# A change to a kernel

A Trainium2 kernel in raw Bass. Each change is traced through the code before it is run; then its result is given, and at the end why.

## The inputs

The reference program's inputs, by name, type and shape:

~~~text
x: float32 [6250, 96]
src: int32 [200000]
dst: int32 [200000]
edge_attr_17: float32 [200000, 17]
edge_attr_32: float32 [200000, 32]
L0_gnn_W: float32 [96, 96]
L0_gnn_b: float32 [96]
L1_gnn_mW1: float32 [128, 96]
L1_gnn_mb1: float32 [96]
L1_gnn_mW2: float32 [96, 96]
L1_gnn_mb2: float32 [96]
L1_gnn_gW1: float32 [128, 96]
L1_gnn_gb1: float32 [96]
L1_gnn_gW2: float32 [96, 1]
L1_gnn_gb2: float32 [1]
L1_gnn_uW1: float32 [192, 96]
L1_gnn_ub1: float32 [96]
L1_gnn_uW2: float32 [96, 96]
L1_gnn_ub2: float32 [96]
L1_gnn_ln_g: float32 [96]
L1_gnn_ln_b: float32 [96]
L2_gnn_W1: float32 [96, 17]
L2_gnn_b1: float32 [96]
L2_gnn_W2: float32 [96, 96]
L2_gnn_b2: float32 [96]
L2_gnn_Ws: float32 [96, 96]
L2_gnn_bs: float32 [96]
L2_gnn_Wn: float32 [96, 96]
L2_gnn_bn: float32 [96]
L3_gnn_W_in: float32 [96, 96]
L3_gnn_b_in: float32 [96]
L3_gnn_gcn_W: float32 [3, 96, 96]
L3_gnn_gcn_b: float32 [3, 96]
L3_gnn_W_out: float32 [96, 96]
L3_gnn_b_out: float32 [96]
~~~

## The kernel

This version passes the check below. Parts that the changes do not touch are left out, as marked.

~~~python
import numpy as np
import concourse.bass as bass
from concourse import mybir
# ... lines 4 to 9 stand in the diff
SP, PE, DVE, POOL, ACTE = (mybir.EngineType.SP, mybir.EngineType.PE, mybir.EngineType.DVE,
                           mybir.EngineType.Pool, mybir.EngineType.Activation)
P = 128
N, D, E = 6250, 96, 200000
EA, EB = 32, 17
NB = -(-N // P)
NP = NB * P
FULL = N // P
REST = N - FULL * P
SC = 16
COLS = -(-(-(-E // P)) // SC) * SC
LAST = E - (P - 1) * COLS
PADDED = COLS * P
ROWS = PADDED + P
assert 0 < LAST <= COLS and LAST % SC == 0
G = 4
GPI = 6
# ... lines 27 to 33 stand in the diff
class Signal:
    def __init__(self, ctx, nc, name):
        self.sem = ctx.enter_context(nc.semaphore(name))
        self.n = 0
def chain(eng, sig, ins):
    ins.then_inc(sig.sem, 1)
    sig.n += 1
    eng.wait_ge(sig.sem, sig.n)
def turns(eng, stages):
    def place(i, s, lag):
        q = i * GPI + (s - lag)
        if isinstance(i, int) and not 0 <= q < Q:
            return None
        return q, i if s >= lag else i - 1, (s - lag) % GPI
    def turn(i):
        for s in range(GPI):
            for work, *lags in stages:
                places = [place(i, s, lag) for lag in lags]
                if len(places) > 1 and any(places):
                    work(*places)
                elif places[0]:
                    work(*places[0])
    turn(0)
    with eng.Fori(1, Q // GPI) as i:
        turn(i)
    turn(Q // GPI)
    turn(Q // GPI + 1)
def wait_past(eng, sem, base, q):
    if isinstance(q, int) and q <= 0:
        return
    eng.wait_ge(sem, base + q)
def graph_kernel(nc, x_in, src_in, dst_in, e17, e32, w):
    out_h = w["out"]
    top = ExitStack()
    with top:
        def sem(name):
            return Signal(top, nc, name)
        def sbuf(name, shape, dt=F32, ctx=top):
            return ctx.enter_context(nc.sbuf_tensor(name, shape, dt))
        pairs_h = nc.dram_tensor("sorted_pairs", (ROWS, 2), I32, kind="Internal").ap()
        attr_a_h = nc.dram_tensor("sorted_attr_32", (ROWS, EA), F32, kind="Internal").ap()
        attr_b_h = nc.dram_tensor("sorted_attr_17", (ROWS, EB), F32, kind="Internal").ap()
        tab_h = nc.dram_tensor("node_rows", (NP, D), F32, kind="Internal").ap()
        tab2_h = nc.dram_tensor("node_rows_wide", (NP, 2 * D), F32, kind="Internal").ap()
# ... lines 78 to 90 left out
        iota = sbuf("iota", [P, P])
        ident = sbuf("ident", [P, P])
        s_sum = sbuf("s_sum", [P, NB])
        s_var = sbuf("s_var", [P, NB])
# ... lines 95 to 102 stand in the diff
        half_gb2 = sbuf("half_gb2", [P, 1])
        u1x = sbuf("u1x", [D, D])
        u1a = sbuf("u1a", [D, D])
# ... lines 106 to 109 left out
        w17 = sbuf("w17", [KB, D])
# ... lines 111 to 119 left out
        made = sem("made")
        vec = sem("vec")
# ... lines 122 to 125 left out
        columns = sem("columns")
# ... lines 127 to 130 left out
        copied = sem("copied")
# ... lines 132 to 148 left out
        idx_ready = [sem(f"idx_ready{k}") for k in range(GPI)]
        attr_ready = [sem(f"attr_ready{k}") for k in range(GPI)]
        gather_go = sem("gather_go")
        passed_t = sem("passed_t")
        passed_v = sem("passed_v")
        gathered = [sem(f"gathered{k}") for k in range(GPI)]
# ... lines 155 to 159 left out
        attrT = sem("attrT")
        attrT_kept = sem("attrT_kept")
        edge_mm = sem("edge_mm")
        edge_used = sem("edge_used")
        edge_act = sem("edge_act")
# ... lines 165 to 168 left out
        def dyn(start, n):
            return bass.ds(start, n)
        sort_ctx = ExitStack()
        with sort_ctx:
            def tmp(name, shape, dt=F32):
                return sbuf(name, shape, dt, sort_ctx)
            dst_i = tmp("dst_i", [P, COLS], I32)
            src_i = tmp("src_i", [P, COLS], I32)
            pairs = tmp("pairs", [P, COLS, 2], I32)
            next_i = tmp("next_i", [P, 1], I32)
            next_f = tmp("next_f", [P, 1])
# ... lines 180 to 185 stand in the diff
            pos = tmp("pos", [P, COLS])
            count = tmp("count", [P, NB])
            before = tmp("before", [P, P])
# ... lines 189 to 206 left out
            HC = SC // 2
            st_a = tmp("st_a", [P, 2, HC, EA])
            st_b = tmp("st_b", [P, 2, HC, EB])
# ... lines 210 to 217 stand in the diff
            ps_ctx = sort_ctx.enter_context(nc.psum_tensor("ps_sort", [P, 8, 512], F32))
            ps = ps_ctx
            with nc.Block("sort") as block:
                @block.sync
                def _(sp):
                    sp.wait_ge(vec.sem, 3)
                    for t, a in ((dst_i, dst_in), (src_i, src_in)):
                        lanes = a[0:(P - 1) * COLS].rearrange("(p j) -> p j", j=COLS)
                        last = a[(P - 1) * COLS:E].rearrange("(p j) -> p j", p=1)
                        sp.dma_start(t[0:96, :], lanes[0:96, :]).then_inc(loaded.sem, 16)
                        sp.dma_start(t[96:P - 1, :], lanes[96:P - 1, :]).then_inc(loaded.sem, 16)
                        sp.dma_start(t[P - 1:P, 0:LAST], last).then_inc(loaded.sem, 16)
                        if t is dst_i:
                            sp.dma_start(next_i[0:P - 2, :], lanes[1:P - 1, 0:1], allow_slow_non_contiguous=True).then_inc(loaded.sem, 16)
                            sp.dma_start(next_i[P - 2:P - 1, :], last[:, 0:1]).then_inc(loaded.sem, 16)
                    sp.wait_ge(rest.sem, 2)
                    sp.dma_start(pairs_h[PADDED:ROWS, :], no_pair[:, :]).then_inc(tails.sem, 16)
                    sp.dma_start(attr_a_h[PADDED:ROWS, :], zeros[:, 0:EA]).then_inc(tails.sem, 16)
                    sp.dma_start(attr_b_h[PADDED:ROWS, :], zeros[:, 0:EB]).then_inc(tails.sem, 16)
# ... lines 237 to 251 stand in the diff
                        (u1x[:, :], w["L1_gnn_uW1"][0:D, :]), (u1a[:, :], w["L1_gnn_uW1"][D:2 * D, :]),
                        (ub1[:, :], w["L1_gnn_ub1"]),
                        (u2[0:D, :], w["L1_gnn_uW2"]), (u2[D:D + 1, :], w["L1_gnn_ub2"]),
                        (lng[:, :], w["L1_gnn_ln_g"].to_broadcast([P, D])),
                        (lnb[:, :], w["L1_gnn_ln_b"].to_broadcast([P, D])),
                        (w17[0:EB, :], w["L2_gnn_W1"]), (w17[EB:KB, :], w["L2_gnn_b1"]),
                        (w2w[0:D, :], w["L2_gnn_W2"]), (w2w[D:D + 1, :], w["L2_gnn_b2"]),
                        (wsT[0:D, :], w["L2_gnn_Ws"]), (wsT[D:D + 1, :], w["L2_gnn_bs"]),
                        (bn_row[D:D + 1, :], w["L2_gnn_bn"]), (wnT[:, :], w["L2_gnn_Wn"]),
                        (winT[0:D, :], w["L3_gnn_W_in"]), (winT[D:D + 1, :], w["L3_gnn_b_in"]),
                        (gcnT[:, :, :], w["L3_gnn_gcn_W"]),
# ... lines 263 to 268 stand in the diff
                    stored.n = 16 * len(loads)
                @block.gpsimd
                def _(g):
                    g.iota(iota[:, :], [[1, P]], base=0, channel_multiplier=0,
                           allow_small_or_imprecise_dtypes=True).then_inc(made.sem, 1)
                    g.iota(tile_no[:, :], [[1, T]], base=0, channel_multiplier=0,
                           allow_small_or_imprecise_dtypes=True).then_inc(made.sem, 1)
                    g.iota(row_f[:, :], [[P, T]], base=0, channel_multiplier=0,
                           allow_small_or_imprecise_dtypes=True).then_inc(made.sem, 1)
                    g.memset(ident[:, :], 0.0).then_inc(made.sem, 1)
                    g.memset(ones_p[:, :], 1.0).then_inc(made.sem, 1)
                    g.memset(before[:, :], 1.0).then_inc(made.sem, 1)
                    g.wait_ge(made.sem, 6)
                    g.affine_select(out=ident[:, :], in_=ident[:, :], compare_op=ALU.not_equal, fill=1.0,
                                    base=0, pattern=[[-1, P]], channel_multiplier=1).then_inc(made.sem, 1)
                    g.affine_select(out=before[:, :], in_=before[:, :], compare_op=ALU.is_gt, fill=0.0,
                                    base=0, pattern=[[1, P]], channel_multiplier=-1).then_inc(made.sem, 1)
                    g.memset(block_w[:, :], float(P)).then_inc(made.sem, 1)
                MADE = 9
                @block.vector
                def _(v):
                    chain(v, vec, v.memset(dst_i[:, :], NP - 1))
# ... lines 291 to 296 stand in the diff
                    v.memset(no_pair[:, 1:2], 2 * NP).then_inc(rest.sem, 1)
                    chain(v, vec, v.memset(w0[D:D + 1, D:D + 1], 1.0))
                    chain(v, vec, v.memset(ones_c[:, :], 1.0))
                    chain(v, vec, v.memset(st_a[:, :, :, :], 0.0))
                    chain(v, vec, v.memset(st_b[:, :, :, :], 0.0))
# ... lines 302 to 307 stand in the diff
                    chain(v, vec, v.tensor_copy(pairs[:, :, 1], dst_i[:, :]))
                    chain(v, vec, v.tensor_tensor(mask[:, 0:COLS - 1], blk_f[:, 0:COLS - 1], blk_f[:, 1:COLS],
                                                  ALU.is_gt))
                    chain(v, vec, v.tensor_tensor(mask[:, COLS - 1:COLS], blk_f[:, COLS - 1:COLS], next_f[:, :],
                                                  ALU.is_gt))
                    chain(v, vec, v.reduce_sum(bad[:, :], mask[:, :], AX.X))
# ... lines 314 to 320 stand in the diff
                    v.wait_ge(vec.sem, vec.n)
                    chain(v, counted, v.tensor_copy(bad[:, :], bad[:, :]))
# ... lines 323 to 356 left out
                def _(pe):
                    pe.wait_ge(made.sem, MADE)
# ... lines 359 to 364 left out
                    for c in range(4):
                        last = pe.matmul(ps[:, 2 + c, 0:PC], block_w[:, :], tile_no[:, c * PC:(c + 1) * PC],
                                         start=True, stop=True)
                    last.then_inc(columns.sem, 1)
                    pe.wait_ge(columns.sem, 2)
                    for c in range(4):
# ... lines 371 to 383 stand in the diff
                        skip_runtime_bounds_check_because="a count of at most one")[1][0] == 1
                def both(eng, body):
# ... lines 386 to 391 left out
                def _(sp):
                    def load(i, k, last):
# ... lines 394 to 396 left out
                        for st, rows, flat in ((st_a, a_rows, e32), (st_b, b_rows, e17)):
                            sp.dma_start(st[0:96, k], rows[0:96, dyn(col, HC), :]).then_inc(stage_in[k].sem, 16)
                            sp.dma_start(st[96:P - 1, k],
                                         rows[96:P - 1, dyn(col, HC), :]).then_inc(stage_in[k].sem, 16)
                            if last:
                                sp.dma_start(st[P - 1:P, k].rearrange("p j c -> p (j c)"),
                                             flat[dyn(col + (P - 1) * COLS, HC), :]
                                             .rearrange("(o j) c -> o (j c)", o=1)).then_inc(stage_in[k].sem, 16)
                            else:
                                sp.sem_inc(stage_in[k].sem, 16)
# ... lines 407 to 415 left out
                    with sp.Else():
                        sp.dma_start(pairs_h[0:PADDED, :].rearrange("(p j) c -> p (j c)", j=COLS),
# ... lines 418 to 420 left out
                def _(a):
                    with a.If(is_unsorted(ACTE)):
                        a.sem_inc(copied.sem, 16 * COPIES)
                    with a.Else():
                        for to, of, c in ((attr_a_h, e32, EA), (attr_b_h, e17, EB)):
                            a.dma_start(to[0:E, :].rearrange("(p j) c -> p (j c)", p=1600),
# ... lines 427 to 433 stand in the diff
                        n0 = n_if = vec.n
                        with v.Fori(0, NB) as b:
                            v.tensor_scalar(mask[:, :], blk_f[:, :], iota[:, dyn(b, 1)], None,
                                            ALU.is_equal).then_inc(vec.sem, 1)
                            v.wait_ge(vec.sem, n0 + b * 3 + 1)
                            v.tensor_tensor_scan(rank[:, :], ones_c[:, :], mask[:, :], offs[:, dyn(b, 1)],
                                                 ALU.mult, ALU.add).then_inc(vec.sem, 1)
                            v.wait_ge(vec.sem, n0 + b * 3 + 2)
                            v.sem_inc(passed_v.sem, 1)
                            v.copy_predicated(pos[:, :], mask[:, :].bitcast(I32), rank[:, :]).then_inc(vec.sem, 1)
# ... lines 444 to 447 left out
                        chain(v, vec, v.tensor_copy(blk_i[:, :], pos[:, :]))
                        def body(i, k):
                            cols = dyn(i * SC + k * HC, HC)
# ... lines 451 to 453 left out
                            v.tensor_copy(pos_ring[:, k, :], blk_i[:, cols]).then_inc(placed.sem, 1)
                        both(v, body)
                    with v.Else():
                        v.sem_inc(vec.sem, vec.n - n_if)
                @block.gpsimd
                def _(g):
                    with g.If(is_unsorted(POOL)):
                        def body(i, k):
                            g.wait_ge(placed.sem, i * 2 + k + 1)
                            g.wait_ge(stage_in[k].sem, (i + 1) * 96)
                            g.sem_inc(scatter_go.sem, 1)
                            for j in range(HC):
                                for a, (to, of) in enumerate(((pairs_h, pair_ring), (attr_a_h, st_a),
                                                              (attr_b_h, st_b))):
                                    g.indirect_dma_start(
                                        out=to, out_offset=bass.IndirectOffsetOnAxis(ap=pos_ring[:, k, j:j + 1], axis=0),
                                        in_=of[:, k, j, :], in_offset=None).then_inc(scattered[k][a].sem, 16)
# ... lines 471 to 474 left out
                    with g.Else():
                        g.sem_inc(scatter_go.sem, 1)
        hT = sbuf("hT", [D + 1, NP])
# ... lines 478 to 482 left out
        with nc.Block("ones") as block:
            @block.gpsimd
            def _(g):
                g.memset(hT[D:D + 1, :], 1.0).then_inc(made.sem, 1)
                g.memset(uT[D:D + 1, :], 1.0).then_inc(made.sem, 1)
# ... lines 488 to 516 left out
        def norm_relu(table):
            with nc.Block() as block, nc.sbuf_tensor(nc_name("sq"), [P, NB, D], F32) as sq:
# ... lines 519 to 523 left out
                def _(g):
                    g.memset(accT[:, :], 0.0).then_inc(made.sem, 1)
# ... lines 526 to 536 left out
        def transpose_nodes(src, dstT):
            with nc.psum_tensor(nc_name("psT"), [P, 2, 4, P], F32) as ps, nc.Block() as block:
# ... lines 539 to 541 left out
                def _(pe):
                    for s in range(GS):
                        pe.wait_ge(turned_kept.sem, s + k0)
                        for j in range(GB):
                            last = pe.transpose(ps[0:D, j // 4, j % 4, :],
                                                src[:, s * GB + j, :],
                                                ident[:, :])
                        last.then_inc(turned.sem, 1)
                @block.scalar
                def _(a):
                    with a.Fori(0, GS) as s:
                        a.wait_ge(turned.sem, s + (t0 + 1))
                        a.activation(dstT[0:D, dyn(s * (GB * P), GB * P)], flat[0:D, 0:GB * P],
# ... lines 555 to 557 left out
        def node_product(terms, width, reader, use_scalar=False, extra=None):
            per = 1 if width > P else 4
            banks = -(-GB // (2 if width > P else 4))
            pitch = 512 // (2 if width > P else 4)
            with nc.psum_tensor(nc_name("psN"), [P, banks * 512 // pitch, pitch], F32) as ps, \
                    nc.Block() as block:
                p0, k0 = product.n, product_kept.n
                @block.tensor
                def _(pe):
                    for s in range(GS):
                        pe.wait_ge(product_kept.sem, s + k0)
                        for j in range(GB):
                            for n, (rowsT, k, wt) in enumerate(terms):
                                last = pe.matmul(ps[:, j, 0:width], rowsT[0:k, (s * GB + j) * P:(s * GB + j + 1) * P], wt,
                                                 start=(n == 0), stop=(n == len(terms) - 1))
                        last.then_inc(product.sem, 1)
                reader(block, ps, p0)
                if extra:
                    extra(block)
                product.n += GS
                product_kept.n += GS
        def edge_pass(kind, table, width, first=False):
            recs = kind != "copy"
            ctx = ExitStack()
            with ctx:
                def tmp(name, shape, dt=F32):
                    return sbuf(nc_name(name), shape, dt, ctx)
                def psum(name, shape):
                    return ctx.enter_context(nc.psum_tensor(nc_name(name), shape, F32))
                gw = width + 1 if first else width
                M = D + 1 if (first or kind == "gated") else D
                rows = tmp("rows", [P, GPI, G, gw])
# ... lines 590 to 602 stand in the diff
                    gate = tmp("gate", [P, 3, G])
                if kind == "filter":
                    ps_t = psum("ps_t", [P, 2, 512])
                    ps_e = psum("ps_e", [P, 2, 512])
                    ps_w = psum("ps_w", [P, 2, G, P])
                    aT = tmp("aT", [KB, 2, 512])
                    hid = tmp("hid", [D + 1, 2, 512])
                    msg = tmp("msg", [P, 3, G, D])
                base = {s: s.n for s in (idx_ready + attr_ready + gathered + [gather_go, fields, src_kept, hot, summed, added,
                                                                attrT, attrT_kept, edge_mm, edge_used, edge_act,
                                                                edge_mm2, logits, gate_ready, gate1])}
                rows_used = summed if kind == "copy" else edge_used
                block = ctx.enter_context(nc.Block())
                def past(eng, sig, q):
# ... lines 617 to 622 stand in the diff
                            skip_runtime_bounds_check_because="clamped to the last tile's row")[1]
                    def load(q, turn, r):
                        past(sp, rows_used, q - (GPI - 1))
                        if first:
                            past(sp, src_kept, q - (GPI - 1))
                            for j, row in enumerate(rows_of(q)):
                                sp.dma_start(idx_ring[:, r, j, :], pairs_h[dyn(row, P), :])\
                                    .then_inc(idx_ready[r].sem, 16)
                        else:
                            sp.dma_start(idx_ring[:, r, :, 0], src_all[:, dyn(q * G, G)])\
# ... lines 633 to 647 stand in the diff
                        g.wait_ge(made.sem, made.n + 1)
                        g.memset(hid[D:D + 1, :, :], 1.0).then_inc(made.sem, 1)
                    def gather(q, turn, r):
                        g.wait_ge(idx_ready[r].sem, base[idx_ready[r]] + (turn + 1) * (16 * (G if first else 1)))
                        g.sem_inc(gather_go.sem, 1)
                        for j in range(G):
                            idx = idx_ring[:, r, j, 0:1]
                            g.indirect_dma_start(
# ... lines 656 to 662 stand in the diff
                    if with_adds:
                        qa, _, ra = with_adds
                        cols = nc.values_load_multi_w_load_instructions(
                            tile_col[0:1, dyn(qa * G, G)], [DVE], min_val=0, max_val=(NB - 1) * P,
                            skip_runtime_bounds_check_because="columns of the blocks, at most the last block's")[1]
                        past(v, summed, qa + 1)
                    if with_hots:
                        q, turn, r = with_hots
                        if first:
                            v.wait_ge(idx_ready[r].sem, base[idx_ready[r]] + (turn + 1) * (16 * G))
                            cs = dyn(q * G, G)
                            v.tensor_tensor(lane_all[:, cs], idx_ring[:, r, :, 1], tile_node[:, cs],
                                            ALU.subtract).then_inc(fields.sem, 1)
                            past(v, fields, q + 1)
                        if kind == "gated":
                            past(v, gate_ready, q + 1)
                            v.tensor_scalar(gate[:, r % 3, :], th[:, r % 3, :], 1.0, None,
                                            ALU.add).then_inc(gate1.sem, 1)
                            past(v, gate1, q + 1)
                        past(v, summed, q - 1)
                    for j in range(G):
                        if with_hots:
                            lane = lane_all[:, dyn(q * G + j, 1)]
                            if kind == "gated":
                                last = v.tensor_scalar(hots[:, r % 2, j, :], iota[:, :], lane,
                                                       gate[:, r % 3, j:j + 1], ALU.is_equal, ALU.mult)
                            else:
                                last = v.tensor_scalar(hots[:, r % 2, j, :], iota[:, :], lane, None, ALU.is_equal)
                            if j == G - 1:
                                last.then_inc(hot.sem, 1)
                        if with_adds:
                            past(v, added, qa * G + j)
                            acc = accT[0:M, dyn(cols[j], P)]
                            v.tensor_tensor(acc, acc, ps_sum[0:M, ra % 2, j, :], ALU.add).then_inc(added.sem, 1)
                def sum_targets(pe, q, turn, r, what):
                    past(pe, hot, q + 1)
                    past(pe, added, (q - 1) * G)
                    for j in range(G):
                        last = pe.matmul(ps_sum[0:M, r % 2, j, :], what(r, j), hots[:, r % 2, j, :],
                                         start=True, stop=True)
                    last.then_inc(summed.sem, 1)
                def transposes(pe, q, turn, r, kk):
                    pe.wait_ge(attr_ready[r].sem, base[attr_ready[r]] + (turn + 1) * (16 * G))
                    past(pe, attrT_kept, q - 1)
                    pe.sem_inc(passed_t.sem, 1)
                    for j in range(G):
                        last = pe.transpose(ps_t[0:kk, r % 2, j * P:(j + 1) * P], attr_ring[:, r, j, :],
                                            ident[:, :])
                    last.then_inc(attrT.sem, 1)
                def keep_attrT(a, q, turn, r, kk, free):
                    past(a, attrT, q + 1)
                    past(a, free, q - 1)
                    a.activation(aT[:, r % 2, :], ps_t[0:kk, r % 2, :], ACT.Copy).then_inc(attrT_kept.sem, 1)
                if kind == "copy":
                    @block.tensor
                    def _(pe):
                        def work(q, turn, r):
                            rows_in(pe, turn, r)
                            sum_targets(pe, q, turn, r, lambda r, j: rows[:, r, j, 0:M])
                        if first:
                            pe.wait_ge(made.sem, made.n)
                        turns(pe, [(work, 0)])
                    @block.vector
                    def _(v):
                        turns(v, [(lambda new, old: hots_and_adds(v, new, old), 0, 1)])
                    if first:
                        @block.scalar
                        def _(a):
                            def keep(q, turn, r):
                                a.wait_ge(idx_ready[r].sem, base[idx_ready[r]] + (turn + 1) * (16 * G))
                                a.activation(src_all[:, dyn(q * G, G)], idx_ring[:, r, :, 0],
                                             ACT.Copy).then_inc(src_kept.sem, 1)
                            turns(a, [(keep, 0)])
                if kind == "gated":
                    @block.tensor
                    def _(pe):
                        pe.wait_ge(made.sem, made.n)
# ... lines 740 to 750 stand in the diff
                    def _(a):
                        def gelu(q, turn, r):
                            past(a, edge_used, q + 1)
                            v4 = act_ring[:, r % 3, :, :, 0:D].rearrange("p j a d -> p (j a) d")
                            a.activation(v4, v4, ACT.Gelu).then_inc(edge_act.sem, 1)
                        def tanh(q, turn, r):
                            past(a, logits, q + 1)
# ... lines 758 to 766 stand in the diff
                            past(v, summed, q - 2)
                            for c in range(2):
                                last = v.tensor_tensor(
                                    act_ring[:, r % 3, 2 * c:2 * c + 2, :, 0:D].rearrange("p j a d -> p (j a) d"),
                                    ps_e[:, r % 2, c, 0:4 * D].rearrange("p (j d) -> p j d", d=D),
                                    rows[:, r, 2 * c:2 * c + 2, :].rearrange("p j (a d) -> p (j a) d", d=D), ALU.add)
                            last.then_inc(edge_used.sem, 1)
                        def dots(q, turn, r):
                            past(v, edge_act, q + 1)
                            for j in range(G):
                                last = v.tensor_tensor_reduce(out=act_ring[:, r % 3, j, 1, 0:D], in0=act_ring[:, r % 3, j, 1, 0:D],
# ... lines 778 to 784 stand in the diff
                        pe.wait_ge(made.sem, made.n)
                        def layer1(q, turn, r):
                            past(pe, attrT_kept, q + 1)
                            past(pe, edge_act, q - 1)
                            pe.matmul(ps_e[0:D, r % 2, :], w17[:, :], aT[:, r % 2, :], start=True,
                                      stop=True).then_inc(edge_mm.sem, 1)
                        def layer2(q, turn, r):
                            past(pe, edge_act, q + 1)
                            past(pe, edge_used, q - 1)
                            for j in range(G):
                                last = pe.matmul(ps_w[:, r % 2, j, 0:D], hid[:, r % 2, j * P:(j + 1) * P], w2w[:, :],
                                                 start=True, stop=True)
                            last.then_inc(edge_mm2.sem, 1)
                        turns(pe, [(lambda q, t, r: transposes(pe, q, t, r, KB), 0), (layer1, 1), (layer2, 2),
                                   (lambda q, t, r: sum_targets(pe, q, t, r, lambda r, j: msg[:, r % 3, j, :]), 4)])
                    @block.scalar
                    def _(a):
                        def relu(q, turn, r):
                            past(a, edge_mm, q + 1)
                            past(a, edge_mm2, q - 1)
                            a.activation(hid[0:D, r % 2, :], ps_e[0:D, r % 2, :], ACT.Relu).then_inc(edge_act.sem, 1)
                        turns(a, [(lambda q, t, r: keep_attrT(a, q, t, r, KB, edge_mm), 0), (relu, 1)])
                    @block.vector
                    def _(v):
                        def times(q, turn, r):
                            rows_in(v, turn, r)
                            past(v, edge_mm2, q + 1)
                            past(v, summed, q - 2)
                            v.tensor_tensor(msg[:, r % 3, :, :], ps_w[:, r % 2, :, 0:D], rows[:, r, :, :],
                                            ALU.mult).then_inc(edge_used.sem, 1)
                        turns(v, [(lambda new, old: hots_and_adds(v, new, old), 4, 5), (times, 3)])
                for r in range(GPI):
                    uses = len(range(r, Q, GPI))
                    idx_ready[r].n += 16 * uses * (G if first else 1)
                    attr_ready[r].n += 16 * uses * G * recs
                    gathered[r].n += 16 * uses * G
                for s in (gather_go, hot, summed):
                    s.n += Q
                added.n += T
                if first:
# ... lines 825 to 833 stand in the diff
                        s.n += Q
        made.n = 11
        blocks_of = lambda t, s: t[:, dyn(s * GB, GB), :]
        part_bc = lambda t, s: t[:, dyn(s * GB, GB)].unsqueeze(2).to_broadcast([P, GB, D])
        def vector_reader(steps, n_chain):
            def reader(block, ps, p0):
                @block.vector
                def _(v):
                    v0 = vec.n
                    with v.Fori(0, GS) as s:
# ... lines 844 to 849 left out
                        last = steps(v, s, ps, link)
                        assert k[0] == n_chain
                        last.then_inc(product_kept.sem, 1)
# ... lines 853 to 862 left out
        made.n += 1
        edge_pass("copy", tab_h, D, first=True)
        def mean_update(v, s, ps, link):
            link(v.tensor_copy(part2[:, :], ps[:, 0:GB, D]))
            link(v.tensor_scalar(dinv[:, dyn(s * GB, GB)], part2[:, :], 1.0, None, ALU.add))
            link(v.tensor_scalar(part2[:, :], part2[:, :], 1.0, None, ALU.max))
            link(v.reciprocal(rdeg[:, dyn(s * GB, GB)], part2[:, :]))
            link(v.tensor_tensor(part[:, :, :], ps[:, 0:GB, 0:D], part_bc(rdeg, s), ALU.mult))
            return v.tensor_tensor(blocks_of(x, s), blocks_of(x, s), part[:, :, :], ALU.add)
        node_product([(accT, D + 1, w0[:, :])], D + 1, vector_reader(mean_update, 5))
# ... lines 873 to 883 left out
        made.n += 1
        transpose_nodes(h, hT)
        def keep_wide(block, ps, p0):
# ... lines 887 to 894 left out
            def _(sp):
                k0, s0 = product_kept.n, stored.n
                with sp.Fori(0, GS) as s:
                    sp.wait_ge(product_kept.sem, s + (k0 + 1))
# ... lines 899 to 905 stand in the diff
            cuts = ((0, 512), (512, GB * P))
            flat_a = ps_a[:, :, :].rearrange("p a b -> p (a b)")
# ... lines 908 to 911 left out
            def _(pe):
                with pe.Fori(0, GS) as s:
                    col = s * (GB * P)
                    pe.wait_ge(turned_kept.sem, s + tk0)
                    for n, (lo, hi) in enumerate(cuts):
                        last = pe.matmul(ps_a[0:D, n, 0:hi - lo], w2m[:, :], accT[:, dyn(col + lo, hi - lo)],
                                         start=True, stop=True)
                    last.then_inc(turned.sem, 1)
                    pe.wait_ge(turned_kept.sem, s + (tk0 + 1))
                    pe.wait_ge(hidden_kept.sem, s + hk0)
                    for n, (lo, hi) in enumerate(cuts):
                        pe.matmul(ps_b[0:D, n, 0:hi - lo], u1x[:, :], hT[0:D, dyn(col + lo, hi - lo)],
                                  start=True, stop=False)
                        last = pe.matmul(ps_b[0:D, n, 0:hi - lo], u1a[:, :], aggT[:, lo:hi], start=False, stop=True)
                    last.then_inc(hidden.sem, 1)
                    pe.wait_ge(hidden_kept.sem, s + (hk0 + 1))
                    pe.wait_ge(product_kept.sem, s + k0)
                    for j in range(GB):
                        last = pe.matmul(ps_c[:, j, 0:D], uT[:, j * P:(j + 1) * P], u2[:, :], start=True, stop=True)
                    last.then_inc(product.sem, 1)
            @block.scalar
            def _(a):
                a.sem_inc(hidden_kept.sem, 1)
# ... lines 935 to 950 left out
        with nc.Block() as block, nc.sbuf_tensor("sq_l1", [P, NB, D], F32) as sq:
# ... lines 952 to 958 left out
        made.n += 1
        transpose_nodes(h, hT)
        edge_pass("filter", tab_h, D)
# ... lines 962 to 964 left out
        node_product([(hT, D + 1, wsT[:, :]), (accT, D, wnT[:, :])], D, vector_reader(relu_add, 0))
        norm_relu(False)
        made.n += 1
        transpose_nodes(h, hT)
# ... lines 969 to 973 left out
        node_product([(hT, D + 1, winT[:, :])], D, vector_reader(enter, 1))
        for layer in range(3):
            store(tab_v, scaled[:, :, :])
            transpose_nodes(scaled, accT)
            edge_pass("copy", tab_h, D)
# ... lines 979 to 985 left out
            node_product([(accT, D, gcnT[:, layer, :])], D, vector_reader(convolve, 3))
        transpose_nodes(cur, hT)
        def finish_x(v, s, ps, link):
            return v.tensor_tensor(blocks_of(x, s), ps[:, 0:GB, 0:D], blocks_of(x, s), ALU.add)
        node_product([(hT, D + 1, woutT[:, :])], D, vector_reader(finish_x, 0))
# ... lines 991 to 1000 left out
def kernel(**inputs):
# ... lines 1002 to 1007 left out
    for name, value in inputs.items():
# ... lines 1009 to 1021 left out
        aps[name] = nc.dram_tensor(f"in_{name}", a.shape, _mybir.dt.from_np(a.dtype), kind="ExternalInput").ap()
# ... lines 1023 to 1026 left out
~~~

## The check

Each version is built for the chip and then run in the instruction-level simulator with its race detector on. The run must end, and the outputs must be finite and agree with the reference within bounds. A version can fail by a data race, a semaphore race, a deadlock, NaN or inf, wrong values, a read of memory that it has not written, or a refusal by the build. The simulator fills memory that was never written with NaN and refuses most reads of bytes that still belong to an earlier tile.

## Change 1, to the kernel above

~~~diff
--- before.py
+++ after.py
@@ -4,6 +4,7 @@
 from contextlib import ExitStack
 F32 = mybir.dt.float32
 I32 = mybir.dt.int32
+BF16 = mybir.dt.bfloat16
 ALU = mybir.AluOpType
 ACT = mybir.ActivationFunctionType
 AX = mybir.AxisListType
@@ -27,7 +28,9 @@
 TILES = (PADDED + NB * (P - 1)) // P
 Q = -(-TILES // G)
 T = Q * G
-KA, KB = EA + 1, EB + 1
+KB = EB + 1
+assert EA * G == P
+ZR = 8
 GB = 7
 GS = NB // GB
 EPS = 1e-5
@@ -95,8 +98,9 @@
         s_std = sbuf("s_std", [P, NB])
         s_rstd = sbuf("s_rstd", [P, NB])
         w0 = sbuf("w0", [D + 1, D + 1])
-        w1n = sbuf("w1n", [D, 2 * D])
-        w1e = sbuf("w1e", [KA, 2 * D])
+        w1n = sbuf("w1n", [D + 1, 2 * D])
+        w1e = sbuf("w1e", [P, G, 2 * D])
+        zeros = sbuf("zeros", [P, ZR * EA])
         w2m = sbuf("w2m", [D + 1, D])
         gw2 = sbuf("gw2", [P, D])
         gb2 = sbuf("gb2", [P, 1])
@@ -180,6 +184,8 @@
             bad = tmp("bad", [P, 1])
             blk_i = tmp("blk_i", [P, COLS], I32)
             blk_f = tmp("blk_f", [P, COLS])
+            blk_h = tmp("blk_h", [P, COLS], BF16)
+            mask_h = tmp("mask_h", [P, COLS], BF16)
             mask = tmp("mask", [P, COLS])
             ones_c = tmp("ones_c", [P, COLS])
             rank = tmp("rank", [P, COLS])
@@ -210,8 +216,6 @@
             pair_ring = tmp("pair_ring", [P, 2, HC, 2], I32)
             pos_ring = tmp("pos_ring", [P, 2, HC], I32)
             no_pair = tmp("no_pair", [P, 2], I32)
-            ZR = 8
-            zeros = tmp("zeros", [P, ZR * EA])
             assert (PADDED - E) % ZR == 0 and (PADDED - E) // ZR <= P
             PC = T // 4
             assert T % 4 == 0 and PC <= 512
@@ -237,15 +241,13 @@
                     sp.wait_ge(tails.sem, 48)
                 @block.scalar
                 def _(a):
-                    a.wait_ge(vec.sem, 5)
+                    a.wait_ge(vec.sem, 6)
                     loads = [
                         (x[:, 0:FULL, :], x_in[0:FULL * P, :].rearrange("(b p) d -> p b d", p=P)),
                         (x[0:REST, FULL, :], x_in[FULL * P:N, :]),
                         (w0[0:D, 0:D], w["L0_gnn_W"]), (w0[D:D + 1, 0:D], w["L0_gnn_b"]),
-                        (w1n[:, 0:D], w["L1_gnn_mW1"][0:D, :]), (w1n[:, D:2 * D], w["L1_gnn_gW1"][0:D, :]),
-                        (w1e[0:EA, 0:D], w["L1_gnn_mW1"][D:D + EA, :]),
-                        (w1e[0:EA, D:2 * D], w["L1_gnn_gW1"][D:D + EA, :]),
-                        (w1e[EA:KA, 0:D], w["L1_gnn_mb1"]), (w1e[EA:KA, D:2 * D], w["L1_gnn_gb1"]),
+                        (w1n[0:D, 0:D], w["L1_gnn_mW1"][0:D, :]), (w1n[0:D, D:2 * D], w["L1_gnn_gW1"][0:D, :]),
+                        (w1n[D:D + 1, 0:D], w["L1_gnn_mb1"]), (w1n[D:D + 1, D:2 * D], w["L1_gnn_gb1"]),
                         (w2m[0:D, :], w["L1_gnn_mW2"]), (w2m[D:D + 1, :], w["L1_gnn_mb2"]),
                         (gw2[:, :], w["L1_gnn_gW2"].to_broadcast([P, D])),
                         (gb2[:, :], w["L1_gnn_gb2"].to_broadcast([P, 1])),
@@ -263,6 +265,10 @@
                         (gcnb[:, :, :], w["L3_gnn_gcn_b"].unsqueeze(0).to_broadcast([P, 3, D])),
                         (woutT[0:D, :], w["L3_gnn_W_out"]), (woutT[D:D + 1, :], w["L3_gnn_b_out"]),
                     ]
+                    for j in range(G):
+                        quarter = w1e[j * EA:(j + 1) * EA, j, :]
+                        loads.append((quarter[:, 0:D], w["L1_gnn_mW1"][D:D + EA, :]))
+                        loads.append((quarter[:, D:2 * D], w["L1_gnn_gW1"][D:D + EA, :]))
                     for dst, src in loads:
                         a.dma_start(dst, src).then_inc(stored.sem, 16)
                     a.wait_ge(stored.sem, 16 * len(loads))
@@ -291,6 +297,7 @@
                     chain(v, vec, v.memset(src_i[:, :], 0))
                     chain(v, vec, v.memset(next_i[:, :], NP - 1))
                     chain(v, vec, v.memset(x[:, FULL:NB, :], 0.0))
+                    chain(v, vec, v.memset(w1e[:, :, :], 0.0))
                     chain(v, vec, v.memset(w0[:, D:D + 1], 0.0))
                     chain(v, rest, v.memset(zeros[:, :], 0.0))
                     chain(v, vec, v.memset(no_pair[:, 0:1], 0))
@@ -302,6 +309,7 @@
                     v.wait_ge(loaded.sem, 128)
                     chain(v, vec, v.tensor_scalar(blk_i[:, :], dst_i[:, :], 7, None, ALU.logical_shift_right))
                     chain(v, vec, v.tensor_copy(blk_f[:, :], blk_i[:, :]))
+                    chain(v, vec, v.tensor_copy(blk_h[:, :], blk_i[:, :]))
                     chain(v, vec, v.tensor_scalar(next_i[:, :], next_i[:, :], 7, None, ALU.logical_shift_right))
                     chain(v, vec, v.tensor_copy(next_f[:, :], next_i[:, :]))
                     chain(v, vec, v.tensor_copy(pairs[:, :, 0], src_i[:, :]))
@@ -314,7 +322,7 @@
                     v.wait_ge(made.sem, MADE)
                     n0 = vec.n
                     with v.Fori(0, NB) as b:
-                        v.tensor_scalar(mask[:, :], blk_f[:, :], iota[:, dyn(b, 1)], None, ALU.is_equal,
+                        v.tensor_scalar(mask_h[:, :], blk_h[:, :], iota[:, dyn(b, 1)], None, ALU.is_equal,
                                         ALU.add, accum_out=count[:, dyn(b, 1)]).then_inc(vec.sem, 1)
                         v.wait_ge(vec.sem, n0 + b + 1)
                     vec.n = n0 + NB
@@ -371,13 +379,13 @@
                         last = pe.matmul(ps[0:1, 2 + c, 0:PC], gap_col[:, :], tile_no[:, c * PC:(c + 1) * PC],
                                          start=True, stop=True)
                     last.then_inc(columns.sem, 1)
+            COPIES = 4
             with nc.Block("arrange") as block:
                 a_rows = e32[0:(P - 1) * COLS, :].rearrange("(p j) c -> p j c", j=COLS)
                 b_rows = e17[0:(P - 1) * COLS, :].rearrange("(p j) c -> p j c", j=COLS)
                 LT = LAST // SC
                 ST = COLS // SC
                 ALL = ST * 16 * HC
-                COPIES = 4
                 def is_unsorted(eng):
                     return nc.values_load_multi_w_load_instructions(
                         disorder[0:1, 0:1], [eng], min_val=0, max_val=1,
@@ -427,7 +435,6 @@
                                         of.rearrange("(p j) c -> p (j c)", p=1600)).then_inc(copied.sem, 16)
                             a.dma_start(to[E:PADDED, :].rearrange("(p j) c -> p (j c)", j=ZR),
                                         zeros[0:(PADDED - E) // ZR, 0:ZR * c]).then_inc(copied.sem, 16)
-                        a.wait_ge(copied.sem, 16 * COPIES)
                 @block.vector
                 def _(v):
                     with v.If(is_unsorted(DVE)):
@@ -590,13 +597,11 @@
                 hots = tmp("hots", [P, 2, G, P])
                 ps_sum = psum("ps_sum", [P, 2, G, P])
                 if recs:
-                    KK, ones_at, attr_h = (KA, EA, attr_a_h) if kind == "gated" else (KB, EB, attr_b_h)
-                    attr_ring = tmp("attr_ring", [P, GPI, G, KK])
+                    attr_ring = tmp("attr_ring", [P, GPI, G, EA if kind == "gated" else KB])
                 idx_ring = tmp("idx_ring", [P, GPI, G, 2 if first else 1], I32)
                 if kind == "gated":
-                    ps_t = psum("ps_t", [P, 2, 512])
                     ps_e = psum("ps_e", [P, 2, 2, 512])
-                    aT = tmp("aT", [KA, 2, 512])
+                    aT = tmp("aT", [P, 2, P])
                     act_ring = tmp("act_ring", [P, 3, G, 2, D + 1])
                     z = tmp("z", [P, 3, G])
                     th = tmp("th", [P, 3, G])
@@ -617,6 +622,8 @@
                     wait_past(eng, sig.sem, base[sig], q)
                 @block.sync
                 def _(sp):
+                    if recs:
+                        sp.wait_ge(copied.sem, 16 * COPIES)
                     def rows_of(q):
                         return nc.values_load_multi_w_load_instructions(
                             tile_row[0:1, dyn(q * G, G)], [SP], min_val=0, max_val=PADDED,
@@ -633,15 +640,19 @@
                                 .then_inc(idx_ready[r].sem, 16)
                         if recs:
                             for j, row in enumerate(rows_of(q)):
-                                sp.dma_start(attr_ring[:, r, j, 0:ones_at], attr_h[dyn(row, P), :])\
-                                    .then_inc(attr_ready[r].sem, 16)
+                                if kind == "gated":
+                                    to = attr_ring[j * EA:(j + 1) * EA, r, :, :]
+                                    of = attr_a_h[dyn(row, P), :].rearrange("(c i) f -> i c f", i=EA)
+                                else:
+                                    to, of = attr_ring[:, r, j, 0:EB], attr_b_h[dyn(row, P), :]
+                                sp.dma_start(to, of).then_inc(attr_ready[r].sem, 16)
                     turns(sp, [(load, 0)])
                 @block.gpsimd
                 def _(g):
                     if first:
                         g.memset(rows[:, :, :, D:D + 1], 1.0).then_inc(made.sem, 1)
-                    if recs:
-                        g.memset(attr_ring[:, :, :, ones_at:KK], 1.0).then_inc(made.sem, 1)
+                    if kind == "filter":
+                        g.memset(attr_ring[:, :, :, EB:KB], 1.0).then_inc(made.sem, 1)
                     if kind == "gated":
                         g.memset(act_ring[:, :, :, 0, D:D + 1], 1.0).then_inc(made.sem, 1)
                     if kind == "filter":
@@ -656,7 +667,7 @@
                                 out=rows[:, r, j, 0:width], out_offset=None, in_=table,
                                 in_offset=bass.IndirectOffsetOnAxis(ap=idx, axis=0)).then_inc(gathered[r].sem, 16)
                     turns(g, [(gather, 0)])
-                made.n += first + 2 * recs
+                made.n += {"copy": int(first), "gated": 1, "filter": 2}[kind]
                 def rows_in(eng, turn, r):
                     eng.wait_ge(gathered[r].sem, base[gathered[r]] + (turn + 1) * (16 * G))
                 def hots_and_adds(v, with_hots, with_adds):
@@ -740,11 +751,12 @@
                         def edge_part(q, turn, r):
                             past(pe, attrT_kept, q + 1)
                             past(pe, edge_used, q - 1)
-                            for j in range(G):
-                                last = pe.matmul(ps_e[:, r % 2, j // 2, (j % 2) * 2 * D:(j % 2 + 1) * 2 * D],
-                                                 aT[:, r % 2, j * P:(j + 1) * P], w1e[:, :], start=True, stop=True)
+                            for c in range(2):
+                                last = pe.matmul(ps_e[:, r % 2, c, 0:4 * D], aT[:, r % 2, :],
+                                                 w1e[:, 2 * c:2 * c + 2, :].rearrange("p j d -> p (j d)"),
+                                                 start=True, stop=True)
                             last.then_inc(edge_mm.sem, 1)
-                        turns(pe, [(lambda q, t, r: transposes(pe, q, t, r, KA), 0), (edge_part, 1),
+                        turns(pe, [(edge_part, 1),
                                    (lambda q, t, r: sum_targets(pe, q, t, r,
                                                                 lambda r, j: act_ring[:, r % 3, j, 0, :]), 4)])
                     @block.scalar
@@ -758,9 +770,15 @@
                             past(a, gate1, q - 2)
                             a.activation(th[:, r % 3, :], z[:, r % 3, :], ACT.Tanh, bias=half_gb2[:, 0:1],
                                          scale=0.5).then_inc(gate_ready.sem, 1)
-                        turns(a, [(lambda q, t, r: keep_attrT(a, q, t, r, KA, edge_mm), 0), (gelu, 2), (tanh, 3)])
+                        turns(a, [(gelu, 2), (tanh, 3)])
                     @block.vector
                     def _(v):
+                        def turn_attrs(q, turn, r):
+                            v.wait_ge(attr_ready[r].sem, base[attr_ready[r]] + (turn + 1) * (16 * G))
+                            past(v, edge_mm, q - 1)
+                            v.sem_inc(passed_v.sem, 1)
+                            v.transpose(aT[:, r % 2, :], attr_ring[:, r, :, :].rearrange("p c f -> p (c f)"))\
+                                .then_inc(attrT_kept.sem, 1)
                         def combine(q, turn, r):
                             rows_in(v, turn, r)
                             past(v, edge_mm, q + 1)
@@ -778,7 +796,8 @@
                                                               in1=gw2[:, :], scale=1.0, scalar=0.0, op0=ALU.mult,
                                                               op1=ALU.add, accum_out=z[:, r % 3, j:j + 1])
                             last.then_inc(logits.sem, 1)
-                        turns(v, [(lambda new, old: hots_and_adds(v, new, old), 4, 5), (combine, 2), (dots, 3)])
+                        turns(v, [(lambda new, old: hots_and_adds(v, new, old), 4, 5), (combine, 2), (dots, 3),
+                                  (turn_attrs, 0)])
                 if kind == "filter":
                     @block.tensor
                     def _(pe):
@@ -825,9 +844,10 @@
                     fields.n += Q
                     src_kept.n += Q
                 if kind != "copy":
-                    for s in (attrT, attrT_kept, edge_mm, edge_used, edge_act):
+                    for s in (attrT_kept, edge_mm, edge_used, edge_act):
                         s.n += Q
                 if kind == "filter":
+                    attrT.n += Q
                     edge_mm2.n += Q
                 if kind == "gated":
                     for s in (logits, gate_ready, gate1):
@@ -899,7 +919,7 @@
                     sp.dma_start(tab2_v[:, dyn(s * GB, GB), :], wide[:, :, :]).then_inc(stored.sem, 16)
                 stored.n += 16 * GS
                 sp.wait_ge(stored.sem, stored.n)
-        node_product([(hT, D, w1n[:, :])], 2 * D, keep_wide)
+        node_product([(hT, D + 1, w1n[:, :])], 2 * D, keep_wide)
         edge_pass("gated", tab2_h, 2 * D)
         with nc.psum_tensor("ps_agg", [P, 2, 512], F32) as ps_a, nc.psum_tensor("ps_hid", [P, 2, 512], F32) as ps_b, \
                 nc.psum_tensor("ps_upd", [P, 8, P], F32) as ps_c, nc.Block() as block:
~~~

### Trace

1. The hunks in order.
   - `BF16` is added. `KA` goes, `KB` stays, `EA * G == P` is asserted, and `ZR` moves up.
   - `w1n` becomes [97,192] and `w1e` becomes [128,4,192]. `zeros` moves to the outer context. `blk_h` and `mask_h` are new bf16 temporaries.
   - ACT waits for `vec` 6. The gated biases load into `w1n` row 96, and `w1e` gets eight loads into diagonal quarters. There is a new `w1e` memset and a new `blk_h` copy, and the counting loop uses bf16.
   - The ACT wait on `copied` goes, and SP waits for it in edge passes with `recs`.
   - Gated: `ps_t` goes, `aT` is [128,2,128], the attribute DMAs land by quarter, and `made` counts change.
   - PE `transposes` and ACT `keep_attrT` leave the gated pass. DVE `turn_attrs` arrives, and `edge_part` does two matmuls.
   - `attrT.n` counts only for filter. The wide node product uses K = 97.

2. Startup order. The `vec` chain is dst_i 1, src_i 2, next_i 3, x 4, w1e 5, w0 column 6. ACT loads x, w0 and w1e, so it needs 4, 6 and 5; `a.wait_ge(vec.sem, 6)` covers all three. SP needs 3 and keeps it. The later memset `w0[D:D+1, D:D+1]` touches a byte range no load writes. `stored.n = 16 * len(loads)` is taken after the appended loads, so its count follows.

3. Counting in bf16. COLS = 1568. Block numbers run from 0 to 6271 >> 7 = 48, all exact in bf16, and `iota` stays fp32. The mask holds 0 or 1. `count` is made by `tmp("count", [P, NB])`, an fp32 tile, so counts up to 1568 are exact. Could a later reader expect `mask` from this loop? The arrange block recomputes `mask` from `blk_f` before its scan, and `bad` is reduced from `mask` before the loop. Lines 323 to 356 are left out. `blk_h` is written in full by a chained copy before the loop. The accumulator's dtype is fp32, so the accumulation itself is not low precision.

4. The copies in flight. Does anything release memory the four ACT copies still use? They read `zeros` and the inputs, and write `attr_a_h` and `attr_b_h`. `zeros` is now allocated with the outer `sbuf`, so closing `sort_ctx` does not give its bytes away, and no printed line rewrites it. The printed readers of `attr_a_h` and `attr_b_h` afterwards are SP loads in gated and filter, behind `sp.wait_ge(copied.sem, 16 * COPIES)`, that is 64. Sorted input gives 4 × 16 = 64, all of which are needed; unsorted gives one `sem_inc` of 64. No partial set of DMA increments can meet 64, so the full-count rule of the Trainium skill's DMA page is kept. The first "copy" pass reads only `pairs_h` and the node table.

5. The layout. For tile j, `to = attr_ring[j*32:(j+1)*32, r, :, :]` and the source is "(c i) f -> i c f". Partition 32j+i, column 32c+f therefore holds edge 32c+i, feature f. Both sides are [32,4,32] with a contiguous last dimension, and the destination stays in partition dim 0. The Trainium skill's VectorE page says the DVE transpose handles a grid of independent 32×32 blocks. Is a full 128×128 transpose wrongly assumed? Block (j,c) turns in place: `aT[32j+f, 32c+i]` is edge 32c+i, feature f of tile j. That makes partition the (tile, feature) pair and column the edge lane, which is exactly what the matmul needs.

6. The product. `w1e[32j+f, j, :]` holds the weights, with zero elsewhere. For c = 0, the rhs is `w1e[:, 0:2, :]` as 384 columns, and output columns 0:192 are tile 0, 192:384 tile 1. For c = 1 they are tiles 2 and 3. `combine` reads `ps_e[:, r % 2, c, 0:4 * D]` with the same layout. 384 fp32 is 1536 bytes, inside one bank. Could a NaN in another tile's quarter leak through 0 × NaN? All four quarters are filled by the four DMAs, rows are clamped to PADDED, and the 128 tail rows are zeros.

7. The bias. It leaves the attribute side and enters `w1n` row 96; `hT[0:97]` carries the ones row set by `g.memset(hT[D:D+1, :], 1.0)`, and `transpose_nodes` writes only rows 0:96. Each gathered wide row has the bias once, and `combine` adds one such row per edge. Once, not twice, because `attr_ring` has no ones column and `w1e` no bias row.

8. Reuse of `aT`. q = 0 and 1 pass without an `edge_mm` wait. For q = 2, slot 0, `past(v, edge_mm, 1)` requires edge_part(0) to be complete. For q = 100, it waits for 99, so edge_part(98) is done. For the last, q = 403, it waits for 402, which is edge_part(401). GPI = 6 is even, so r % 2 equals q % 2.

9. Reuse of `attr_ring`. load(6) waits `edge_used` ≥ 1. combine(0) waited `edge_mm` ≥ 1, edge_part(0) waited `attrT_kept` ≥ 1, and that is incremented by the transpose completing. So the read is over before the write. `attr_ready[0]` is waited at 64 by turn 0; increments toward 128 start only after load(6), hence after that wait.

10. Does the new DVE order close a cycle? At step t the DVE runs hots(t−4) with adds(t−5), combine(t−2), dots(t−3), turn_attrs(t). combine(t−2) needs edge_part(t−2), which PE runs at step t−1 and which needs turn_attrs(t−2) from DVE step t−2 and `edge_used` ≥ t−3 from combine(t−4), also step t−2. adds(t−5) needs sum_targets(t−5), PE step t−1, which needs hots(t−5), DVE step t−1. hots(t−4) needs tanh(t−4), which needs dots(t−4), DVE step t−1. turn_attrs(t) needs load(t), which needs combine(t−6), DVE step t−4. Every edge points back. Q = 404 leaves turns 67 and 68 to drain through `place`.

11. Counters. Gated has one memset and adds 1 to `made`; filter has two and adds 2, and its `made.n + 1` follows the column memset; copy adds 1 only if first. Gated never increments `attrT` and no longer counts it; `attrT_kept` gets Q from DVE. `passed_v` has no printed waiter.

12. Space and PSUM. Persistent SBUF grows by 2304 bytes for `w1e` plus 1024 for `zeros`, which was only moved. The sort scope grows by 2 × 3136 = 6272 bytes for `blk_h` and `mask_h`, less the 1024 of `zeros`; left-out allocations prevent a full total. Gated PSUM falls from 8 banks to 6: `ps_sum` 2, `ps_e` 4. PE writes one `ps_e` slot while DVE reads the other, in different banks, guarded by `edge_used` ≥ q−1.

13. Weighing. No fault is met in the printed lines. The riskiest new access is the DVE write of `aT` against the PE read for q−2, closed by `past(v, edge_mm, q - 1)`; next is the ACT copy left in flight, closed by the outer `zeros` and SP's wait for 64. Remaining doubt sits with the builder's view of the bf16 mask with an accumulator and the left-out space. The forecast is a pass.

Verdict before the run: it passes the check (chance of passing: 83 in 100).

### Result

The version passed the check.

## Why change 1 passed

A near version failed with a data race:

~~~text
PsumBankConflict: PSUM bank conflict (core 0): PE WRITE(ps_e_15) and the earlier PE WRITE(ps_e_15) both use PSUM bank 2, partitions 0-31, and nothing orders them: the earlier instruction is PE instruction #1775 and engine PE is only synchronized with PE instructions through #1774. PSUM collision: two Tensor Engine matmuls from different row tiles (stationary operands at SBUF partitions 0 and 32, tiling mode 32x128) write the same PSUM bank quadrant (partitions 0-127 and 0-127) without ordering. The PE array runs different row tiles of one tiling mode concurrently; on trn2 this is NRT error 1004 (PSUM_COLLISION) at 4 or more fp32 columns per matmul and silently wrong sums at 1-2 columns.
[cut]
~~~

From that version to this one:

~~~diff
--- before.py
+++ after.py
@@ -100,5 +100,5 @@
         w0 = sbuf("w0", [D + 1, D + 1])
         w1n = sbuf("w1n", [D + 1, 2 * D])
-        w1e = sbuf("w1e", [P, 2 * D])
+        w1e = sbuf("w1e", [P, G, 2 * D])
         zeros = sbuf("zeros", [P, ZR * EA])
         w2m = sbuf("w2m", [D + 1, D])
@@ -242,5 +242,5 @@
                 @block.scalar
                 def _(a):
-                    a.wait_ge(vec.sem, 5)
+                    a.wait_ge(vec.sem, 6)
                     loads = [
                         (x[:, 0:FULL, :], x_in[0:FULL * P, :].rearrange("(b p) d -> p b d", p=P)),
@@ -266,7 +266,8 @@
                         (woutT[0:D, :], w["L3_gnn_W_out"]), (woutT[D:D + 1, :], w["L3_gnn_b_out"]),
                     ]
-                    for k in range(0, P, EA):
-                        loads.append((w1e[k:k + EA, 0:D], w["L1_gnn_mW1"][D:D + EA, :]))
-                        loads.append((w1e[k:k + EA, D:2 * D], w["L1_gnn_gW1"][D:D + EA, :]))
+                    for j in range(G):
+                        quarter = w1e[j * EA:(j + 1) * EA, j, :]
+                        loads.append((quarter[:, 0:D], w["L1_gnn_mW1"][D:D + EA, :]))
+                        loads.append((quarter[:, D:2 * D], w["L1_gnn_gW1"][D:D + EA, :]))
                     for dst, src in loads:
                         a.dma_start(dst, src).then_inc(stored.sem, 16)
@@ -297,4 +298,5 @@
                     chain(v, vec, v.memset(next_i[:, :], NP - 1))
                     chain(v, vec, v.memset(x[:, FULL:NB, :], 0.0))
+                    chain(v, vec, v.memset(w1e[:, :, :], 0.0))
                     chain(v, vec, v.memset(w0[:, D:D + 1], 0.0))
                     chain(v, rest, v.memset(zeros[:, :], 0.0))
@@ -750,8 +752,8 @@
                             past(pe, attrT_kept, q + 1)
                             past(pe, edge_used, q - 1)
-                            for j in range(G):
-                                last = pe.matmul(ps_e[:, r % 2, j // 2, (j % 2) * 2 * D:(j % 2 + 1) * 2 * D],
-                                                 aT[j * EA:(j + 1) * EA, r % 2, :], w1e[j * EA:(j + 1) * EA, :],
-                                                 start=True, stop=True, tile_position=(j * EA, 0))
+                            for c in range(2):
+                                last = pe.matmul(ps_e[:, r % 2, c, 0:4 * D], aT[:, r % 2, :],
+                                                 w1e[:, 2 * c:2 * c + 2, :].rearrange("p j d -> p (j d)"),
+                                                 start=True, stop=True)
                             last.then_inc(edge_mm.sem, 1)
                         turns(pe, [(edge_part, 1),
~~~

The edge product could most easily have broken in how four 32-feature tiles share the PE array. The near version issued one matmul per tile with `tile_position=(j * EA, 0)`. It wrote to `ps_e[:, r % 2, j // 2, ...]`, so j = 0 and 1 used row tiles 0 and 32 but one bank, as did j = 2 and 3 with row tiles 64 and 96. The message reports stationary operands at partitions 0 and 32 writing bank 2. That is likely the j = 0, 1 pair. Their column ranges are disjoint, but the deciding rule, given by the message and the PSUM page, goes by bank and quadrant: different row tiles of one tiling mode run concurrently and may not write one there unordered. PE queue order is not enough.

Here `aT[:, r % 2, :]` puts all 128 partitions in each stationary operand, so there are no separate row tiles. The c = 0 and c = 1 outputs also lie in different banks, 384 fp32 or 1536 bytes each. Each tile's product stays separate because `v.memset(w1e[:, :, :], 0.0)` leaves zero outside the diagonal blocks filled through `w1e[j * EA:(j + 1) * EA, j, :]`. That memset is the fifth `vec` increment, and ACT's `a.wait_ge(vec.sem, 6)` orders it before the loads.

This version on a chip: not run.

The trace in hindsight. The forecast was right. Step 6 decided it in substance, with one block-diagonal product per pair of tiles and one bank per output, and step 5 gave the matching layout. The trace never asked whether row tiles could collide, which the near run shows to be the real hazard; step 13 ranked reuse of `aT` as riskiest instead. Step 2 is false at "so it needs 4, 6 and 5": the `w0` loads write columns 0:96 while the sixth increment's memset writes column 96, so those loads overlap no memset and the printed loads need only 5. Waiting for 6 is safe. Step 3 left lines 323 to 356 open, and step 12 left the SBUF total open. The pass settles the builder's acceptance of the bf16 mask with an fp32 accumulator, and the space.

To carry over. When small-K matmuls are packed into the PE array, check that unordered matmuls from different row tiles of one tiling mode never write one PSUM bank and quadrant, even in disjoint columns. If a full-K block-diagonal operand replaces them, check that its off-diagonal zeros are written before the blocks are loaded.
